# A change to a kernel

A Trainium2 kernel in raw Bass. Each change is traced through the code before it is run; then its result is given, and at the end why.

## The inputs

The reference program's inputs, by name, type and shape:

~~~text
x: float32 [64, 128, 256]
ctx_1024: float32 [64, 128, 256]
mask_BxS2_ik0: int32 [64, 128]
g_xattn: float32 [1]
g_ffn: float32 [1]
L0_xattn_Wq: float32 [256, 256]
L0_xattn_bq: float32 [256]
L0_xattn_Wk: float32 [256, 256]
L0_xattn_bk: float32 [256]
L0_xattn_Wv: float32 [256, 256]
L0_xattn_bv: float32 [256]
L0_ffn_Wg: float32 [8, 256]
L0_ffn_W1: float32 [8, 512, 256]
L0_ffn_W2: float32 [8, 256, 512]
L0_ffn_W3: float32 [8, 512, 256]
~~~

## The kernel

This version passes the check below. Parts that the changes do not touch are left out, as marked.

~~~python
from contextlib import ExitStack
import numpy as np
import concourse.bass as bass
from concourse import mybir
F32 = mybir.dt.float32
BF16 = mybir.dt.bfloat16
FP16 = mybir.dt.float16
F32R = mybir.dt.float32r
I32 = mybir.dt.int32
U32 = mybir.dt.uint32
ALU = mybir.AluOpType
ACT = mybir.ActivationFunctionType
# ... lines 13 to 17 left out
GB = 4
GT = GB * P
KD = D // P
VW = 32
EPS = 1e-5
MASKED = float(2 ** 30)
# ... lines 24 to 26 left out
ROW = D + E
RG = 32
TILES = HEADS * RG // P
MASK_ROW, MAX_ROW = 1, RG - 1
A_K, B_K = RG - 1, RG
MAGIC = 1597463007.0
Q_SENT, K_SENT = 16 * 4, 16 * 5
LN_OPS = 16
ROUNDS = 10
DVE_CUTS, ACT_CUTS = 3, 3
# ... lines 37 to 43 stand in the diff
OT_AT = 2
R_AT, ST_AT = P, 2 * P
class Batch:
    def __init__(self, k, s, total):
        self.k, self.s, self.total = k + s // 8, s % 8, total
    def back(self, n):
        return Batch(self.k, self.s - n, self.total)
    @property
    def ok(self):
        return 0 <= 8 * self.k + self.s < self.total
    def times(self, n, more=0):
        return self.k * (8 * n) + (self.s * n + more)
# ... lines 56 to 64 left out
    def group(self):
        return Group(self.k, self.s // GB, self.total // GB)
class Group:
    def __init__(self, k, p, total):
        self.k, self.p, self.total = k + p // 2, p % 2, total
    def on(self, n):
        return Group(self.k, self.p + n, self.total)
    @property
    def ok(self):
        return 0 <= 2 * self.k + self.p < self.total
    def times(self, n, more=0):
        return self.k * (2 * n) + (self.p * n + more)
    def turn(self, n, more=0):
        return self.k * n + more
    @property
    def tok(self):
        return self.k * (2 * GT) + self.p * GT
    @property
    def tile(self):
        return self.k * (2 * P) + self.p * P
# ... lines 85 to 94 left out
def attention(nc, ctx, w, x, ctx_t, mask, g_x, wq, bq, wk, bk, wv, bv, wg_t, out, rows, scores_t,
              mask_bias):
    n_tok = x.shape[0]
    NB = n_tok // P
    NG = NB // GB
    def sb(name, shape, dt=F32):
        return ctx.enter_context(nc.sbuf_tensor(name, shape, dt))
    def sem(name):
        return ctx.enter_context(nc.semaphore(name))
    def bank(name, dt=F32):
        return ctx.enter_context(nc.psum_tensor(name, [P, 512], dt))
# ... lines 106 to 113 left out
    mask_nat = sb("mask_nat", [NB, P], I32)
    bias_nat = sb("bias_nat", [NB, P])
    x_in = [sb(f"x_in{p}", [P, GB, D]) for p in range(2)]
    c_t = sb("c_t", [P, KD, GT])
    c_hi = [sb(f"c_hi{p}", [P, KD, GT], F32R) for p in range(2)]
    c_lo = [sb(f"c_lo{p}", [P, KD, GT], F32R) for p in range(2)]
# ... lines 120 to 125 left out
    q_st = [sb(f"q_st{p}", [P, TILES, GT]) for p in range(2)]
# ... lines 127 to 152 left out
    b_ps = [bank(f"b_ps{i}") for i in range(2)]
# ... lines 154 to 157 left out
    s_wq, s_wk, s_wv, s_misc = sem("s_wq"), sem("s_wk"), sem("s_wv"), sem("s_misc")
    s_ones, s_zero, s_rows1 = sem("s_ones"), sem("s_zero"), sem("s_rows1")
    s_bias, s_bias_st, s_gx = sem("s_bias"), sem("s_bias_st"), sem("s_gx")
# ... lines 161 to 163 left out
    xh_done, ch_done, cl_done = sem("xh_done"), sem("ch_done"), sem("cl_done")
    s_mv1, s_ln1, s_xn = sem("s_mv1"), sem("s_ln1"), sem("s_xn")
    s_st1 = sem("s_st1")
    f_done = sem("f_done")
    f_free = [sem(f"f_free{i}") for i in range(2)]
    q_done, k_done = sem("q_done"), sem("k_done")
# ... lines 170 to 187 left out
    ln2_last, n_act, n_dve = sem("ln2_last"), sem("n_act"), sem("n_dve")
    xt_last, xo_act, xo_dve = sem("xt_last"), sem("xo_act"), sem("xo_dve")
    expert_of, row_of = sb("expert_of", [E, P]), sb("row_of", [VW, P])
    def steps(eng, step):
        for g in range(NG):
            for j in range(GB):
                step(eng, Batch(g // 2, 4 * (g % 2) + j, NB))
    def batch(n):
        return Batch(n // 8, n % 8, NB)
    def group(n):
# ... lines 198 to 203 stand in the diff
        return scores_all[:, bass.ds(g.tile, P)]
# ... lines 205 to 213 stand in the diff
            def load_const(dst, src, ready):
                sp.dma_start(dst, src).then_inc(ready, 16)
            def square(m):
                return m.rearrange("(k p) n -> p k n", p=P)
            def over_rows(v):
                return v.rearrange("(a n) -> a n", a=1).to_broadcast([P, v.shape[0]])
            def load_x(g):
                if g.ok:
                    wait(sp, s_xn, g.times(4, -4))
                    sp.dma_start(x_in[g.p][:], x[bass.ds(g.tok, GT), :].rearrange("(t p) d -> p t d", p=P)).then_inc(s_x[g.p], 16)
            def load_c(g):
                if g.ok:
                    wait(sp, cl_done, g.times(KD))
                    sp.dma_start(c_t[:], ctx_t[:, bass.ds(g.tok, GT)].rearrange("(k p) t -> p k t", p=P)).then_inc(s_c, 16)
            def load_mask(g):
                if g.ok:
                    wait(sp, f_free[1], g.times(4, -6))
# ... lines 231 to 233 left out
            def stack_q(g):
# ... lines 235 to 237 left out
                for m in range(KD):
                    sp.wait_ge(q_done, g.times(2, m + 1))
                    for s in range(2):
                        to, from_ = spread(q_st[g.p], q_val, m, s)
# ... lines 242 to 246 left out
            def stack_k(g):
                if not g.ok:
                    return
                if not first(g):
                    mask_row(g)
                for m in range(KD):
                    sp.wait_ge(k_done, g.times(2, m + 1))
# ... lines 254 to 260 left out
            def max_rows(b):
                if b.ok:
                    sp.wait_ge(neg_done, b.times(1, 1))
                    sp.dma_start(q_st[b.group.p][MAX_ROW:P:RG, :, b.j * P:(b.j + 1) * P], neg_m[b.s % 2][:]).then_inc(s_m[b.s % 2], 16)
# ... lines 265 to 269 left out
                if g.ok:
                    sp.wait_ge(st_out, g.times(1, 1))
                    sp.dma_start(rows[bass.ds(g.tok, GT), :].rearrange("(t p) d -> p t d", p=P), row[g.p]).then_inc(s_row[g.p], 16)
            load_x(Group(0, 0, NG))
            load_c(Group(0, 0, NG))
            load_const(mask_nat[:], mask, s_misc)
            load_x(Group(0, 1, NG))
            load_mask(Group(0, 0, NG))
            sp.wait_ge(s_ones, 4)
            for p in range(2):
# ... lines 280 to 288 stand in the diff
            load_const(gx_raw[:], over_rows(g_x), s_misc)
            for u in range(GB):
                load_const(wg_sb[:, :, u, :], square(wg_t), s_misc)
            def step(sp, b):
                g = b.group
                max_rows(b.back(1))
                if b.j == 0:
                    if first(g):
                        load_c(g.on(2))
                        load_x(g.on(2))
                        load_mask(g.on(2))
                    residual(g)
                if b.j == 1:
                    stack_k(g.on(1))
                    store_x2(g.on(-2))
                if b.j == 2:
                    stack_q(g.on(1))
                    store_rows(g.on(-3))
                    load_x(g.on(3))
                if b.j == 3:
                    load_c(g.on(3))
                    load_mask(g.on(3))
            steps(sp, step)
            max_rows(batch(NB - 1))
            store_x2(group(NG - 2))
            store_rows(group(NG - 3))
            store_x2(group(NG - 1))
            for p in range(2):
                sp.wait_ge(s_out[p], 16 * (NG // 2))
            sp.wait_ge(s_rows1, 16 * 2)
        @block.gpsimd
# ... lines 320 to 325 stand in the diff
                               pattern=[[-1, P]], channel_multiplier=1).then_inc(w["s_id"], 1)
            pool.memset(v_aug[0][:], 0.0).then_inc(s_zero, 1)
            def rsqrt(c, var, v, y, t):
                c.link(pool.tensor_scalar(v[:], var, EPS, None, ALU.add))
                c.link(pool.tensor_scalar(y[:].bitcast(I32), v[:].bitcast(I32), -0.5, MAGIC, ALU.mult, ALU.add))
                for _ in range(3):
                    c.link(pool.tensor_tensor(t[:], y[:], y[:], ALU.mult))
                    c.link(pool.tensor_tensor(t[:], t[:], v[:], ALU.mult))
                    c.link(pool.tensor_scalar(t[:], t[:], -0.5, 1.5, ALU.mult, ALU.add))
                    c.link(pool.tensor_tensor(y[:], y[:], t[:], ALU.mult))
            def scales(c, mv, v, y, t, nm):
                rsqrt(c, mv[:, :, 1], v, y, t)
                c.link(pool.tensor_tensor(t[:], mv[:, :, 0], y[:], ALU.mult))
                c.link(pool.tensor_scalar(nm[:], t[:], -1.0, None, ALU.mult))
# ... lines 340 to 350 left out
            def context_lo(g):
                if g.ok:
                    wait(pool, f_done, g.times(8, -8))
                    for k in range(KD):
                        pool.wait_ge(ch_done, g.times(KD, k + 1))
                        pool.tensor_tensor(c_lo[g.p][:, k, :], c_t[:, k, :], c_hi[g.p][:, k, :].bitcast(F32), ALU.subtract).then_inc(cl_done, 1)
            def add_rows(b):
                if b.ok:
# ... lines 359 to 363 left out
                        wait(pool, xn2_done, g.times(4, -4))
                    pool.tensor_tensor(x2[g.p][:, b.j, :], o_n[:], x_res[g.p][:, b.j, :], ALU.add).then_inc(x2_done, 1)
            def search_consts():
                c = Chain(pool, s_turn)
                c.link(pool.memset(in_turn[:], 1.0))
                c.link(pool.affine_select(out=in_turn[:], in_=in_turn[:], compare_op=ALU.is_ge, fill=0.0, base=0,
                                          pattern=[[-E, GB]], channel_multiplier=1))
                c.link(pool.affine_select(out=in_turn[:], in_=in_turn[:], compare_op=ALU.is_ge, fill=0.0, base=E - 1,
                                          pattern=[[E, GB]], channel_multiplier=-1))
                for i in range(CUTS):
# ... lines 374 to 383 stand in the diff
                if b.j == 1:
                    ln1(g.on(2))
                if b.j == 2:
                    context_lo(g.on(2))
                if b.j == 0:
                    ln2_scales(g.on(-2))
                if at_last(b, 0, 0):
                    search_consts()
            steps(pool, step)
            add_rows(batch(NB - 4))
            ln2_scales(group(NG - 2))
            add_rows(batch(NB - 3))
            add_rows(batch(NB - 2))
# ... lines 397 to 403 stand in the diff
                    act.activation(xn_hi[:, k, :], f_bank(g, k)[:], ACT.Copy).then_inc(xh_done, 1)
            def weights_hi(i, ready):
                act.wait_ge(ready, 32)
                act.activation(w_hi[i][:], w_raw[i][:], ACT.Copy).then_inc(wh_done, 1)
            def context_hi(g):
                if g.ok:
                    act.wait_ge(s_c, g.times(16, 16))
                    wait(act, f_done, g.times(8, -8))
                    for k in range(KD):
                        act.activation(c_hi[g.p][:, k, :], c_t[:, k, :], ACT.Copy).then_inc(ch_done, 1)
# ... lines 414 to 419 stand in the diff
                    act.activation(q_val[:, m, :], f_bank(g, 4 + m)[:], ACT.Identity, bias=bq_sb[:, m:m + 1]).then_inc(f_free[m], 1)
                    act.wait_ge(f_free[m], g.times(4, 3))
                    act.sem_inc(q_done, 1)
            def normalise(g, ts):
                if g.ok:
                    if first(g):
                        act.wait_ge(s_ln0, LAST_OPS)
                    else:
                        act.wait_ge(s_ln1, g.times(LN_OPS))
                    wait(act, f_done, g.times(8, -6))
                    act.wait_ge(s_x[g.p], g.turn(16, 16))
                    for t in ts:
                        act.activation(xn[:, t, :], x_in[g.p][:, t, :], ACT.Identity, bias=nm1[:, t:t + 1],
                                       scale=y1[:, t:t + 1]).then_inc(s_xn, 1)
            def exp(b, q, ps=b_ps):
# ... lines 435 to 469 left out
                act.dma_start(bias[:], v).then_inc((s_wk, s_wq, s_wv)[i], 16)
            load_weights(0, wk, bk_sb, bk)
            load_weights(1, wq, bq_sb, bq)
            load_weights(2, wv, bv_sb, bv.rearrange("(a n) -> a n", a=1).to_broadcast([P, D]))
            g = Group(0, 0, NG)
            context_hi(g)
            weights_hi(0, s_wk)
            weights_hi(1, s_wq)
            normalise(g, range(GB))
# ... lines 479 to 488 stand in the diff
                    xt2_copy(g.on(-3), b.j)
# ... lines 490 to 500 stand in the diff
                pv_copy(b.back(3))
                if b.j == 1:
                    router_out(g.on(-3))
                exp(b.back(2), 2)
                exp(b.back(2), 3)
# ... lines 506 to 512 stand in the diff
                if b.j == 3:
                    xn_t_out(g.on(2), 0)
                if at_last(b, 0, 2):
                    act.wait_ge(s_misc, 16 * 6)
                    act.activation(gx[:], gx_raw[:], ACT.Tanh).then_inc(s_gx, 1)
            def last_rows(ts):
                act.wait_ge(ln2_last, LAST_OPS)
                act.wait_ge(s_row[1], group(NG - 1).turn(16))
                for t in ts:
                    act.activation(row[1][:, t, 0:D], x2[1][:, t, :], ACT.Identity, bias=nm3[:, t:t + 1],
# ... lines 523 to 531 left out
            for q in range(4):
                exp(batch(NB - 2), q, b_ps if q < 2 else a_ps)
            router_out(group(NG - 3))
            pv_copy(batch(NB - 3))
            for q in range(4):
                exp(batch(NB - 1), q, b_ps if q < 2 else a_ps)
            pv_copy(batch(NB - 2))
            pv_copy(batch(NB - 1), f_ps)
            normalise2(group(NG - 2), range(GB))
            xt2_copy(group(NG - 2), 0, b_ps[1])
            xt2_copy(group(NG - 2), 1, a_ps[1])
            last_rows((0, 2))
            router_out(group(NG - 2))
            last_turned()
            router_out(group(NG - 1))
            act.wait_ge(s_const, CUTS)
            act.activation(sign_junk[:], nth[:], ACT.Sign).then_inc(w["s_sign"], 1)
# ... lines 549 to 556 stand in the diff
                dve.wait_ge(s_x[g.p], g.turn(16, 16))
                wait(dve, s_ln1, g.times(LN_OPS, -LN_OPS))
                for t in ts:
                    dve.bn_stats(stats1[:, t, :], x_in[g.p][:, t, :]).then_inc(s_st1, 1)
                dve.wait_ge(s_st1, g.times(4, ts[-1] + 1))
                for t in ts:
                    dve.bn_aggr(mv1[:, t, :], stats1[:, t, :]).then_inc(s_mv1, 1)
            def weights_rest(i):
                dve.wait_ge(wh_done, i + 1)
                dve.tensor_tensor(w_lo[i][:], w_raw[i][:], w_hi[i][:].bitcast(F32), ALU.subtract).then_inc(wl_done, 1)
            def xn_rest(g, k):
                if g.ok:
                    dve.wait_ge(xh_done, g.times(2, k + 1))
# ... lines 570 to 583 stand in the diff
                    dve.wait_ge(f_done, g.times(8, 7 + i))
                    if first(g):
                        dve.wait_ge(q_done, i + 1)
                    if i == 0:
                        wait(dve, pv_done, g.times(4, -4))
                    for t in range(2):
                        ins = dve.tensor_tensor(v_aug[g.p][:, 2 * i + t, :, 0:DH],
                                                f_bank(g, 6 + i)[:, t * D:(t + 1) * D].rearrange("p (h d) -> p h d", d=DH),
                                                bv_sb[:].rearrange("p (h d) -> p h d", d=DH), ALU.add)
                    ins.then_inc(f_free[i], 1)
# ... lines 594 to 611 left out
            def again():
                dve.wait_ge(w["s_id"], 2)
# ... lines 614 to 617 left out
            def of_turns():
# ... lines 619 to 621 left out
                dve.tensor_scalar(same_act[:], m_ps[:, R_AT:R_AT + P], -0.5, 0.0, ALU.mult, ALU.add).then_inc(s_same, 1)
                dve.tensor_scalar(off_expert[:], m_ps[:, R_AT:R_AT + P], 1.0, BIG, ALU.subtract, ALU.mult).then_inc(s_same, 1)
            folds = [0]
            def fold(v0, v1, u):
# ... lines 626 to 628 left out
                if u == 0:
                    dve.tensor_scalar(to, by_turn[:, v0:v1, 0, :], turn[:, 0:1], 0.0, ALU.mult, ALU.add).then_inc(s_fold, 1)
                else:
                    dve.scalar_tensor_tensor(out=to, in0=by_turn[:, v0:v1, u, :], scalar=turn[:, u:u + 1], in1=to,
                                             op0=ALU.mult, op1=ALU.add).then_inc(s_fold, 1)
# ... lines 634 to 637 left out
            def own_bounds():
# ... lines 639 to 641 left out
                c.link(dve.tensor_tensor(bcast[:], found, off_expert[:].unsqueeze(1).to_broadcast([P, 2, P]), ALU.add))
                c.link(dve.tensor_reduce(own_ends[:], bcast[:], AX_X, ALU.max))
            def first_cuts():
                c = Chain(dve, s_bound, 2)
                dve.tensor_scalar(low[0][:], own_ends[:, 1:2], -1.0, None, ALU.mult).then_inc(s_low, 1)
                dve.tensor_copy(cuts[:, SLOTS - 2:SLOTS - 1], own_ends[:, 0:1]).then_inc(s_top, 1)
                c.link(dve.tensor_tensor(span_[:], own_ends[:, 0:1], own_ends[:, 1:2], ALU.add))
                dve.wait_ge(s_const, CUTS + ROUNDS)
                c.link(dve.tensor_scalar(steps_[:], powers[:], span_[:, 0:1], None, ALU.mult))
                dve.wait_ge(s_low, 1)
                dve.tensor_scalar(cuts[:, 0:CUTS], nth[:], steps_[:, 0:1], low[0][:, 0:1], ALU.mult, ALU.add).then_inc(s_cut, 1)
# ... lines 653 to 660 left out
            def scale_out(b, ps=o_ps, to=o_n):
# ... lines 662 to 664 left out
                dve.tensor_scalar(rden_g[:], rden[:], gx[:, 0:1], None, ALU.mult).then_inc(rg_done, 1)
# ... lines 666 to 669 left out
                dve.tensor_tensor(to[:].rearrange("p (h d) -> p h d", d=DH), o[:, :, 0:DH],
                                  rden_g[:].unsqueeze(2).to_broadcast([P, HEADS, DH]), ALU.mult).then_inc(ot_out, 1)
# ... lines 672 to 680 left out
                dve.bn_aggr(mv2[g.p][:, b.j, :], stats2[:]).then_inc(mv2_done, 1)
            def scales_of(c, mean, var, v, y, t, nm):
                c.link(dve.tensor_scalar(v[:], var, EPS, None, ALU.add))
                c.link(dve.tensor_scalar(y[:].bitcast(I32), v[:].bitcast(I32), -0.5, MAGIC, ALU.mult, ALU.add))
                for _ in range(3):
                    c.link(dve.tensor_tensor(t[:], y[:], y[:], ALU.mult))
                    c.link(dve.scalar_tensor_tensor(out=t[:], in0=t[:], scalar=-0.5, in1=v[:], op0=ALU.mult, op1=ALU.mult))
                    c.link(dve.scalar_tensor_tensor(out=y[:], in0=t[:], scalar=1.5, in1=y[:], op0=ALU.add, op1=ALU.mult))
                c.link(dve.scalar_tensor_tensor(out=nm[:], in0=mean, scalar=-1.0, in1=y[:], op0=ALU.mult, op1=ALU.mult))
                assert c.n == LAST_OPS
# ... lines 691 to 728 stand in the diff
                scale_out(b.back(4))
# ... lines 730 to 741 stand in the diff
                    score_ends(b.group.on(-3))
                    row_scores(b.group.on(-3))
                if at_last(b, 0, 0):
                    again()
                if at_last(b, 0, 1):
                    of_turns()
                for u in range(GB):
                    if at_last(b, NG - 1, u):
                        dve.wait_ge(s_same, 4)
                        dve.wait_ge(r_out, NG - 4)
                        fold(0, NG // GB - 1, u)
            def add_last():
# ... lines 754 to 756 left out
                dve.tensor_tensor(x2[1][:, b.j, :], o_n_last[:], x_res[1][:, b.j, :], ALU.add).then_inc(x2_done, 1)
# ... lines 758 to 760 left out
            def last_rows(ts):
                dve.wait_ge(s_row[1], group(NG - 1).turn(16))
                for t in ts:
                    dve.tensor_scalar(row[1][:, t, 0:D], x2[1][:, t, :], y3[:, t:t + 1], nm3[:, t:t + 1], ALU.mult,
                                      ALU.add).then_inc(n_dve, 1)
# ... lines 766 to 787 left out
            divide(batch(NB - 1), b_ps[0])
            scale_out(batch(NB - 1), b_ps[0], o_n_last)
# ... lines 790 to 795 left out
            last_turned()
            fold_last(2)
            first_cuts()
            fold_last(3)
        @block.tensor
        def _(pe):
            def front(g, u):
                if not g.ok:
                    return
                i = u % 2
# ... lines 806 to 811 stand in the diff
                else:
                    pe.wait_ge(f_free[1 - i], g.times(4, (u - 1) // 2 + 1))
                if u < 2:
                    pe.wait_ge(s_xn, g.times(4, 4))
                    for t in range(GB):
                        mm = pe.transpose(ps[:, t * P:(t + 1) * P], xn[:, t, u * P:(u + 1) * P], ident[:])
                elif u < 6:
                    w_, hi, lo = (0, c_hi[g.p], c_lo[g.p]) if u < 4 else (1, xn_hi, xn_lo)
                    if first(g):
                        pe.wait_ge(wl_done, w_ + 1)
# ... lines 822 to 830 stand in the diff
                        mm = pe.matmul(ps[:], a[w_][:, k, cols], x_[:, k, :], start=(n == 0), stop=(n == len(passes_) - 1))
                else:
                    if first(g):
                        pe.wait_ge(wl_done, 3)
                    for t in range(2):
                        tok = slice((2 * (u - 6) + t) * P, (2 * (u - 6) + t + 1) * P)
                        passes_ = [(x_[g.p], a, k) for x_, a in ((c_hi, w_hi), (c_hi, w_lo), (c_lo, w_hi)) for k in range(KD)]
                        for n, (x_, a, k) in enumerate(passes_):
                            mm = pe.matmul(ps[:, t * D:(t + 1) * D], x_[:, k, tok], a[2][:, k, :], start=(n == 0), stop=(n == len(passes_) - 1))
                mm.then_inc(f_done, 1)
            def scores(b, x):
# ... lines 842 to 852 left out
                for t in range(TILES):
                    for i in range(2):
                        if b.ok:
                            r, tok = RG * (2 * x + i), slice(b.j * P, (b.j + 1) * P)
                            p = b.group.p
                            mm = pe.matmul(a_ps[i][:, t * P:(t + 1) * P], q_st[p][r:r + A_K, t, tok], k_st[p][r:r + A_K, t, tok],
# ... lines 859 to 861 left out
                    for i in range(2):
                        if back.ok:
                            r, tok = RG * (2 * (1 - x) + i), slice(back.j * P, (back.j + 1) * P)
                            p = back.group.p
                            mm = pe.matmul(b_ps[i][:, t * P:(t + 1) * P], k_st[p][r:r + B_K, t, tok], q_st[p][r:r + B_K, t, tok],
# ... lines 867 to 869 left out
            def values(b, q, back, ps=pv_ps):
                if not b.ok:
                    return
                if q == 0:
                    if b.j in (1, 2) and back.ok:
                        pe.wait_ge(xt2_out, back.times(2, b.j))
                    pe.wait_ge(f_free[1], b.group.times(4, 4))
                    pe.wait_ge(f_free[0], b.group.times(4, 4))
# ... lines 878 to 907 left out
            def turns(b):
                pe.wait_ge(s_turn, 3)
                pe.wait_ge(s_again, 2)
                pe.wait_ge(f_free[1], 4)
# ... lines 912 to 919 left out
            def max_t(b):
                use, g = b.back(1), b.group.on(-3)
                if use.ok:
                    if use.k + use.s == 0:
                        pe.wait_ge(f_free[1], 4)
# ... lines 925 to 949 left out
            def last_scores(b, x):
# ... lines 951 to 954 left out
                ps, p, tok = (b_ps, a_ps)[x], b.group.p, slice(b.j * P, (b.j + 1) * P)
                for t in range(TILES):
                    for i in range(2):
                        r = RG * (2 * (1 - x) + i)
                        mm = pe.matmul(ps[i][:, t * P:(t + 1) * P], k_st[p][r:r + B_K, t, tok], q_st[p][r:r + B_K, t, tok],
# ... lines 960 to 970 left out
                            mm.then_inc(xt_last, 1)
            def last_router():
                pe.wait_ge(r_out, NG - 1)
                for k in range(KD):
                    pe.wait_ge((xo_act, xo_dve)[k], 1)
                    for t in range(GB):
                        mm = pe.matmul(m_ps[VW * t:VW * (t + 1), R_AT:R_AT + P], wg_sb[:, k, :, :].rearrange("p u e -> p (u e)"), xn2_t[:, k, t * P:(t + 1) * P],
                                       start=(k == 0), stop=(k == KD - 1))
                mm.then_inc(r_done, 1)
# ... lines 980 to 989 stand in the diff
                g = b.group
                if at_last(b, 1, 3):
                    pe.wait_ge(s_vones, 2)
                if at_last(b, 3, 0):
# ... lines 994 to 1008 stand in the diff
                if b.j == 0:
                    xn2_back(g.on(-3), 1, b)
                if b.j == 1:
                    scores_back(g.on(-3), b)
                if at_last(b, 0, 1):
                    turns(b)
            steps(pe, step)
            edge = batch(NB)
            max_t(edge)
            pe.wait_ge(f_free[0], 4 * NG)
            pe.wait_ge(f_free[1], 4 * NG)
# ... lines 1020 to 1034 left out
            out_back(batch(NB - 1), b_ps[0])
            spread_ends()
            xn2_back(group(NG - 2), 0, None, b_ps[1])
# ... lines 1038 to 1047 left out
def choose_and_run(nc, ctx, w, rows, scores_t, g_f, w1_t, w3_t, w2_t, out):
# ... lines 1049 to 1054 left out
    NG = n_tok // GT
# ... lines 1056 to 1061 left out
    def sb(name, shape, dt=F32):
        return ctx.enter_context(nc.sbuf_tensor(name, shape, dt))
    def sem(name):
        return ctx.enter_context(nc.semaphore(name))
# ... lines 1066 to 1086 left out
    before, tile_diff, from_last = sb("before", [TP, TP], FP16), sb("tile_diff", [TP, TP], FP16), sb("from_last", [TP, TP], FP16)
# ... lines 1088 to 1165 left out
    def gpsimd(pool):
# ... lines 1167 to 1186 left out
        c.link(pool.tensor_scalar(before[:], less_before[:], -1.0, 0.0, ALU.mult, ALU.add))
# ... lines 1188 to 1194 left out
        c.link(pool.tensor_tensor(tile_diff[:], tile_diff[:], from_last[:], ALU.subtract))
# ... lines 1196 to 1216 left out
        def add(e):
# ... lines 1218 to 1220 left out
            for st in range(ST):
                pool.wait_ge(y_out, ST * e + st + 1)
                pool.indirect_dma_start(out[:, :], bass.IndirectOffsetOnAxis(ap=idx_add[e % 2][:, st:st + 1], axis=0),
                                        y[st][:], None, compute_op=ALU.add).then_inc(s_add[st], 16)
        gather(0, range(HT))
        gather(1, range(HT))
        for e in range(E):
            add(e)
# ... lines 1229 to 1301 left out
    def vector(dve):
        def count_(r):
            dve.wait_ge(s_cut, r + 1)
            for n in range(DVE_CUTS):
                at = CUTS * r + n
                dve.tensor_scalar(junk_d[:, n, :], sc[:], cuts[:, at:at + 1], -float(GT // 2), ALU.is_ge, ALU.add,
                                  accum_out=cnt_d[:, n:n + 1]).then_inc(s_cnt_d, 1)
        def top(r):
# ... lines 1310 to 1316 left out
            if r == 2:
                dve.wait_ge(s_top, 3)
                dve.tensor_scalar(neg_top[:], top_all[:], -1.0, None, ALU.mult).then_inc(s_top, 1)
# ... lines 1320 to 1324 left out
        def next_base(r):
            if r == ROUNDS - 1:
                return
            if r > 0:
                dve.scalar_tensor_tensor(out=low[r % 2][:], in0=passes[:, r - 1:r], scalar=steps[:, r - 1:r], in1=low[1 - r % 2][:],
                                         op0=ALU.mult, op1=ALU.add).then_inc(s_low, 1)
                dve.wait_ge(s_low, r + 1)
            dve.tensor_scalar(base[:], nth[:], steps[:, r + 1:r + 2], low[r % 2][:, 0:1], ALU.mult, ALU.add).then_inc(s_base, 1)
        def decide(r):
            dve.wait_ge(s_tot, r + 1)
            dve.tensor_scalar(ge[:, CUTS * r:CUTS * (r + 1)], tot_ps[:, 0:CUTS], float(CAP - n_tok // 2), 0.0, ALU.is_ge, ALU.add,
                              accum_out=passes[:, r:r + 1]).then_inc(s_ge, 1)
            dve.wait_ge(s_ge, r + 1)
            if r < ROUNDS - 1:
                dve.wait_ge(s_base, r + 1)
                dve.scalar_tensor_tensor(out=cuts[:, CUTS * (r + 1):CUTS * (r + 2)], in0=steps[:, r:r + 1].to_broadcast([P, CUTS]),
                                         scalar=passes[:, r:r + 1], in1=base[:], op0=ALU.mult, op1=ALU.add).then_inc(s_cut, 1)
# ... lines 1342 to 1348 left out
        dve.scalar_tensor_tensor(out=failed[:], in0=ge[:], scalar=BIG, in1=cuts[:], op0=ALU.mult, op1=ALU.add).then_inc(s_out, 1)
        dve.tensor_scalar(passed_[:], ge[:], 1.0, BIG, ALU.subtract, ALU.mult).then_inc(s_out, 1)
        dve.wait_ge(s_out, 2)
        dve.tensor_tensor(passed_[:], passed_[:], cuts[:], ALU.add).then_inc(s_out, 1)
# ... lines 1353 to 1357 left out
        dve.tensor_tensor(by_pair[:], pair[:].unsqueeze(2).to_broadcast([P, EP, 2]),
                          lo_hi[:].unsqueeze(1).to_broadcast([P, EP, 2]), ALU.mult).then_inc(s_pair, 1)
# ... lines 1360 to 1363 left out
        def rank_tied(a):
            dve.tensor_scalar(above[:, a, :], ts[:, a, :], th[:, a, 1:2], 0.0, ALU.is_gt, ALU.add,
                              accum_out=n_above[:, a:a + 1]).then_inc(s_above, 1)
            dve.wait_ge(s_above, a + 1)
            dve.scalar_tensor_tensor(out=tied[:, a, :], in0=ts[:, a, :], scalar=th[:, a, 0:1], in1=above[:, a, :],
                                     op0=ALU.is_ge, op1=ALU.subtract).then_inc(s_tied, 1)
            dve.wait_ge(s_tied, a + 1)
            dve.tensor_tensor_scan(place[:, a, :], ones_h[:], tied[:, a, :], 0.0, ALU.mult, ALU.add).then_inc(s_place, 1)
        def choose(a):
            dve.wait_ge(s_left, a + 1)
            dve.scalar_tensor_tensor(out=chosen[:, a, :], in0=place[:, a, :], scalar=mat_ps[a][0:TP, LEFT_AT:LEFT_AT + 1],
                                     in1=tied[:, a, :], op0=ALU.is_le, op1=ALU.mult).then_inc(s_taken, 1)
            dve.wait_ge(s_taken, a + 1)
            dve.tensor_tensor(chosen[:, a, :], chosen[:, a, :], above[:, a, :], ALU.add).then_inc(s_chosen, 1)
            dve.wait_ge(s_chosen, a + 1)
            dve.tensor_tensor_scan(count[:, a, :], ones_h[:], chosen[:, a, :], 0.0, ALU.mult, ALU.add).then_inc(s_count, 1)
# ... lines 1380 to 1384 left out
        def positions(e, sts):
            if e < E:
                for st in sts:
# ... lines 1388 to 1391 left out
                    dve.tensor_scalar(cnt_junk[n % 2][:], g[:, 0:P], slot_of[:, st:st + 1], g[:, P:P + 1],
                                      ALU.is_le, ALU.add, accum_out=pos[:, n:n + 1]).then_inc(s_pos, 1)
# ... lines 1394 to 1404 left out
        def weights_lo(e, i):
            if e < E:
# ... lines 1407 to 1411 left out
                dve.tensor_tensor(w_lo[e % 2][i][:], raw_w[e % 2][i][:], w_hi[e % 2][i][:].bitcast(F32), ALU.subtract).then_inc(w_lo_done, 1)
        def tokens_lo(e, i):
            if e < E:
# ... lines 1415 to 1418 left out
                dve.tensor_tensor(x_lo[e % 2][:, k, cols], t_ps[i % 2][:, 0:SPAN], x_hi[e % 2][:, k, cols].bitcast(F32),
                                  ALU.subtract).then_inc(t_out, 1)
# ... lines 1421 to 1426 left out
        def weights(e):
# ... lines 1428 to 1432 left out
            dve.tensor_scalar(weight[e % 2][:], e_s[:], inv[:, 0:1], gf[:, 0:1], ALU.mult, ALU.mult).then_inc(s_wt, 1)
        def gate(e, n):
            dve.wait_ge(h3_done, HID * e + n + 1)
            dve.wait_ge(silu_done, HID * e + n + 1)
            dve.tensor_tensor(act_h[n % 4][:], act_h[n % 4][:], h3_ps[n % 2][:, 0:SPAN], ALU.mult).then_inc(gate_done, 1)
        def product_lo(e, n):
# ... lines 1439 to 1441 left out
            dve.tensor_tensor(hid_lo[n // FT][:, n % FT, :], act_h[n % 4][:], hid_hi[n // FT][:, n % FT, :].bitcast(F32),
                              ALU.subtract).then_inc(hid_lo_done, 1)
# ... lines 1444 to 1659 left out
def build(nc, x, ctx_t, mask, g_x, g_f, wq, bq, wk, bk, wv, bv, wg_t, w1_t, w3_t, w2_t, out):
# ... lines 1661 to 1664 left out
    with ExitStack() as whole:
        w = {"ident": whole.enter_context(nc.sbuf_tensor("ident", [P, P], F32)),
             "sc": whole.enter_context(nc.sbuf_tensor("sc", [P, n_tok // CHUNKS], F32)),
             "rm": whole.enter_context(nc.sbuf_tensor("rm", [P, 2, n_tok // GT], F32)),
             "nth": whole.enter_context(nc.sbuf_tensor("nth", [P, CUTS], F32)),
             "powers": whole.enter_context(nc.sbuf_tensor("powers", [P, ROUNDS], F32)),
             "steps": whole.enter_context(nc.sbuf_tensor("steps", [P, ROUNDS], F32)),
             "cuts": whole.enter_context(nc.sbuf_tensor("cuts", [P, SLOTS], F32)),
             "low": [whole.enter_context(nc.sbuf_tensor(f"low{i}", [P, 1], F32)) for i in range(2)],
             "ends": whole.enter_context(nc.sbuf_tensor("ends", [P, 2], F32)),
             "same": whole.enter_context(nc.sbuf_tensor("same", [P, P], FP16)),
             "same_act": whole.enter_context(nc.sbuf_tensor("same_act", [P, P], FP16)),
             "xg": [whole.enter_context(nc.sbuf_tensor(f"xg{p}", [P, n_tok // E // P, ROW], F32)) for p in range(2)],
             "s_id": whole.enter_context(nc.semaphore("s_id")),
             "s_ends": whole.enter_context(nc.semaphore("s_ends")),
             "s_cut": whole.enter_context(nc.semaphore("s_cut")),
             "s_low": whole.enter_context(nc.semaphore("s_low")),
             "s_top": whole.enter_context(nc.semaphore("s_top")),
             "s_sign": whole.enter_context(nc.semaphore("s_sign")),
             "s_scr": whole.enter_context(nc.semaphore("s_scr")),
             "s_row": [whole.enter_context(nc.semaphore(f"s_row{p}")) for p in range(2)],
             "rm_done": whole.enter_context(nc.semaphore("rm_done")),
# ... lines 1687 to 1730 left out
~~~

## The check

Each version is built for the chip and then run in the instruction-level simulator with its race detector on. The run must end, and the outputs must be finite and agree with the reference within bounds. A version can fail by a data race, a semaphore race, a deadlock, NaN or inf, wrong values, a read of memory that it has not written, or a refusal by the build. The simulator fills memory that was never written with NaN and refuses most reads of bytes that still belong to an earlier tile.

## Change 1, to the kernel above

~~~diff
--- before.py
+++ after.py
@@ -37,7 +37,7 @@
 CUTS = DVE_CUTS + ACT_CUTS
 SLOTS = CUTS * ROUNDS + 2
 SEEN = 14
-WARM = 20
+WARM = 34
 LAST_OPS = 12
 CHUNKS = P // E
 BIG = 1e30
@@ -198,6 +198,8 @@
         return Group(n // 2, n % 2, NG)
     def first(g):
         return 2 * g.k + g.p == 0
+    def second(g):
+        return 2 * g.k + g.p == 1
     def at_last(b, g, j):
         return 2 * b.group.k + b.group.p == g and b.j == j
     def scores_of(g):
@@ -205,9 +207,9 @@
     def f_bank(g, u):
         if first(g):
             return (f_ps, m_ps, a_ps[0], a_ps[1], b_ps[0], b_ps[1], pv_ps, o_ps)[u]
+        if second(g) and u < 2:
+            return b_ps[u]
         return f_ps
-    def f_place(g, u):
-        return (2, 3, 0, 1, 4, 5, 6, 7)[u] if first(g) else u
     with nc.Block() as block:
         @block.sync
         def _(sp):
@@ -280,9 +282,9 @@
                 load_const(k_st[p][MAX_ROW:P:RG, :, :], q_st[p][MAX_ROW:P:RG, :, :], s_rows1)
             sp.wait_ge(s_bias, 1)
             sp.dma_start(mask_bias.rearrange("a (b s) -> (a b) s", s=P), bias_nat[:]).then_inc(s_bias_st, 16)
-            load_c(Group(0, 1, NG))
             sp.wait_ge(s_bias_st, 16)
             mask_row(Group(0, 0, NG))
+            load_c(Group(0, 1, NG))
             stack_k(Group(0, 0, NG))
             stack_q(Group(0, 0, NG))
             load_mask(Group(0, 1, NG))
@@ -320,6 +322,7 @@
         def _(pool):
             for p in range(2):
                 pool.memset(k_st[p][:], 0.0).then_inc(s_ones, 1)
+            pool.memset(q_st[1][:], 1.0).then_inc(s_ones, 1)
             pool.memset(ident[:], 0.0).then_inc(w["s_id"], 1)
             pool.wait_ge(w["s_id"], 1)
             pool.affine_select(out=ident[:], in_=ident[:], compare_op=ALU.not_equal, fill=1.0, base=0,
@@ -374,10 +377,9 @@
                     pool.memset(nth[:, i:i + 1], i + 1.0).then_inc(s_const, 1)
                 for r in range(ROUNDS):
                     pool.memset(powers[:, r:r + 1], (1.0 + 2.0 ** -20) / float(CUTS + 1) ** (r + 1)).then_inc(s_const, 1)
-            context_lo(Group(0, 0, NG))
             ln1(Group(0, 1, NG))
+            context_lo(Group(0, 1, NG))
             pool.memset(v_aug[1][:], 0.0).then_inc(s_zero, 1)
-            context_lo(Group(0, 1, NG))
             def step(pool, b):
                 g = b.group
                 add_rows(b.back(4))
@@ -397,7 +399,7 @@
         @block.scalar
         def _(act):
             def f_wait(g, u):
-                act.wait_ge(f_done, g.times(8, f_place(g, u) + 1))
+                act.wait_ge(f_done, g.times(8, u + 1))
             def xn_t_out(g, k):
                 if g.ok:
                     f_wait(g, k)
@@ -414,6 +416,8 @@
             def q_out(g, m):
                 if g.ok:
                     f_wait(g, 4 + m)
+                    if first(g):
+                        act.wait_ge(k_done, m + 1)
                     if m == 0:
                         last = g.on(-1)
                         wait(act, s_q[last.p], last.turn(Q_SENT, Q_SENT))
@@ -479,10 +483,12 @@
             weights_hi(2, s_wv)
             for k in range(KD):
                 xn_t_out(g, k)
-            normalise(Group(0, 1, NG), range(GB))
+            context_hi(Group(0, 1, NG))
             for m in range(KD):
                 q_out(g, m)
-            context_hi(Group(0, 1, NG))
+            normalise(Group(0, 1, NG), range(GB))
+            for k in range(KD):
+                xn_t_out(Group(0, 1, NG), k)
             def step(act, b):
                 g, f = b.group, b.group.on(1)
                 if b.j < 2:
@@ -490,11 +496,11 @@
                 exp(b.back(2), 0)
                 negate(b.back(1))
                 exp(b.back(2), 1)
-                if b.j == 0:
-                    if first(g):
-                        xn_t_out(f, 0)
+                if b.j == 0 and not first(g):
                     xn_t_out(f, 1)
-                if b.j == 2:
+                if b.j == 1 and first(g):
+                    q_out(f, 0)
+                if b.j == 2 and not first(g):
                     q_out(f, 1)
                 if b.j == 3:
                     normalise2(g.on(-2), (2, 3))
@@ -506,7 +512,7 @@
                 if b.j == 0:
                     context_hi(g.on(2))
                 if b.j == 1:
-                    q_out(f, 0)
+                    q_out(f, 1 if first(g) else 0)
                     normalise2(g.on(-2), (0, 1))
                 if b.j == 2:
                     normalise(g.on(2), range(GB))
@@ -549,8 +555,7 @@
         @block.vector
         def _(dve):
             dve.memset(warm[:], 0.0).then_inc(s_warm, 1)
-            for p in range(2):
-                dve.memset(q_st[p][:], 1.0).then_inc(s_ones, 1)
+            dve.memset(q_st[0][:], 1.0).then_inc(s_ones, 1)
             def stats(g, ts):
                 if not g.ok:
                     return
@@ -570,14 +575,14 @@
                     dve.tensor_tensor(xn_lo[:, k, :], f_bank(g, k)[:], xn_hi[:, k, :].bitcast(F32), ALU.subtract).then_inc(f_free[k], 1)
             def make_k(g, m):
                 if g.ok:
-                    dve.wait_ge(f_done, g.times(8, f_place(g, 2 + m) + 1))
+                    dve.wait_ge(f_done, g.times(8, 3 + m))
                     dve.wait_ge(s_mask[g.p], g.turn(16, 16))
                     if m == 0:
                         last = g.on(-1)
                         wait(dve, s_k[last.p], last.turn(K_SENT, K_SENT))
                     dve.scalar_tensor_tensor(out=k_val[:, m, :], in0=f_bank(g, 2 + m)[:], scalar=bk_sb[:, m:m + 1],
                                              in1=mask_b[g.p][:], op0=ALU.add, op1=ALU.mult).then_inc(f_free[m], 1)
-                    dve.wait_ge(f_free[m], g.times(4, 1 if first(g) else 2))
+                    dve.wait_ge(f_free[m], g.times(4, 2))
                     dve.sem_inc(k_done, 1)
             def make_v(g, i):
                 if g.ok:
@@ -691,38 +696,47 @@
             def v_ones(p):
                 dve.wait_ge(s_zero, p + 1)
                 dve.memset(v_aug[p][:, :, :, DH:DH + 1], 1.0).then_inc(s_vones, 1)
+            def first_context_lo():
+                for k in range(KD):
+                    dve.wait_ge(ch_done, k + 1)
+                    dve.tensor_tensor(c_lo[0][:, k, :], c_t[:, k, :], c_hi[0][:, k, :].bitcast(F32), ALU.subtract).then_inc(cl_done, 1)
             g = Group(0, 0, NG)
+            dve.wait_ge(s_misc, 16)
+            dve.tensor_scalar(bias_nat[:], mask_nat[:], -1.0, MASKED, ALU.add, ALU.mult).then_inc(s_bias, 1)
             stats(g, range(GB))
             dve.wait_ge(s_mv1, GB)
             scales_of(Chain(dve, s_ln0), mv1[:, :, 0], mv1[:, :, 1], v1, y1, t1, nm1)
-            dve.wait_ge(s_misc, 16)
-            dve.tensor_scalar(bias_nat[:], mask_nat[:], -1.0, MASKED, ALU.add, ALU.mult).then_inc(s_bias, 1)
+            first_context_lo()
             weights_rest(0)
             stats(Group(0, 1, NG), range(GB))
             weights_rest(1)
+            for k in range(KD):
+                xn_rest(g, k)
             for m in range(KD):
                 make_k(g, m)
-            for k in range(KD):
-                xn_rest(g, k)
             weights_rest(2)
             v_ones(0)
             dve.wait_ge(s_wv, 32)
             for i in range(2):
                 make_v(g, i)
-            v_ones(1)
+            for k in range(KD):
+                xn_rest(Group(0, 1, NG), k)
             def step(dve, b):
                 f = b.group.on(1)
                 if at_last(b, 1, 0):
                     dve.wait_ge(s_gx, 1)
                 maximum(b, 0)
                 maximum(b, 1)
-                if b.j == 0:
-                    if first(b.group):
-                        xn_rest(f, 0)
+                if b.j == 0 and not first(b.group):
                     xn_rest(f, 1)
-                if b.j == 1:
+                if b.j == 0 and first(b.group):
+                    make_k(f, 0)
+                if b.j == 1 and not first(b.group):
                     make_k(f, 1)
-                if b.j == 3:
+                if b.j == 2 and first(b.group):
+                    v_ones(1)
+                    make_v(f, 0)
+                if b.j == 3 and not first(b.group):
                     make_v(f, 1)
                 divide(b.back(4))
                 row_stats(b.back(5))
@@ -730,12 +744,12 @@
                 maximum(b, 2)
                 maximum(b, 3)
                 if b.j == 0:
-                    make_k(f, 0)
+                    make_k(f, 1 if first(b.group) else 0)
                     stats(b.group.on(2), (0, 1))
                 if b.j == 1:
                     stats(b.group.on(2), (2, 3))
                 if b.j == 2:
-                    make_v(f, 0)
+                    make_v(f, 1 if first(b.group) else 0)
                 if b.j == 3:
                     xn_rest(b.group.on(2), 0)
                 if b.j == 1:
@@ -806,6 +820,8 @@
                 ps = f_bank(g, u)
                 if first(g):
                     pass
+                elif second(g) and u < 2:
+                    pe.wait_ge(q_done, KD)
                 elif u == 0:
                     wait(pe, f_free[0], g.times(4))
                     wait(pe, f_free[1], g.times(4))
@@ -822,9 +838,8 @@
                     if u < 4:
                         pe.wait_ge(cl_done, g.times(KD, KD))
                     else:
-                        turned = 2 if first(g) else 1
-                        pe.wait_ge(f_free[0], g.times(4, turned))
-                        pe.wait_ge(f_free[1], g.times(4, turned))
+                        pe.wait_ge(f_free[0], g.times(4, 1))
+                        pe.wait_ge(f_free[1], g.times(4, 1))
                     cols = slice(i * P, (i + 1) * P)
                     passes_ = [(a, x_, k) for a, x_ in ((w_hi, hi), (w_lo, hi), (w_hi, lo)) for k in range(KD)]
                     for n, (a, x_, k) in enumerate(passes_):
@@ -980,10 +995,11 @@
             pe.wait_ge(s_warm, 1)
             for n in range(WARM):
                 pe.matmul(pv_ps[:], warm[:, 0:P], warm[:], start=True, stop=True)
-            for u in (2, 3, 0, 1, 4, 5, 6, 7):
-                if u == 0:
-                    pe.wait_ge(w["s_id"], 2)
+            pe.wait_ge(w["s_id"], 2)
+            for u in range(8):
                 front(Group(0, 0, NG), u)
+            for u in range(KD):
+                front(Group(0, 1, NG), u)
             pe.wait_ge(s_rows1, 16 * 2)
             pe.wait_ge(s_vones, 1)
             def step(pe, b):
@@ -994,15 +1010,19 @@
                     pe.wait_ge(s_misc, 16 * 6)
                 scores(b, 0)
                 max_t(b)
-                if b.j == 0 and first(g):
-                    front(g.on(1), 0)
-                front(g.on(1), 2 * b.j + 1)
+                if not first(g):
+                    front(g.on(1), 2 * b.j + 1)
+                elif b.j < 3:
+                    front(g.on(1), 2 * b.j + 2)
                 for q in range(4):
                     values(b.back(3), q, g.on(-3))
                 if b.j == 1:
                     router(g.on(-3), b)
                 scores(b, 1)
-                front(*((g.on(1), 2 * b.j + 2) if b.j < 3 else (g.on(2), 0)))
+                if b.j == 3:
+                    front(g.on(2), 0)
+                else:
+                    front(g.on(1), 2 * b.j + (3 if first(g) else 2))
                 out_back(b.back(3))
                 if b.j == 3:
                     xn2_back(g.on(-2), 0, b)
~~~

### Trace

1. Hunks in order.
- `WARM` 20 to 34: more matmuls into `pv_ps`.
- `second(g)` added; group 1 takes `b_ps[u]` for u=0,1; `f_place` removed.
- SP: `load_c(Group(0, 1, NG))` moves behind `mask_row(Group(0, 0, NG))`.
- Pool: gains the `q_st[1]` memset, loses `context_lo` of group 0; the `v_aug[1]` memset moves last.
- ACT: `f_wait` uses u+1; `q_out` of group 0 waits on `k_done`; prologue and first-group steps are reordered.
- DVE: only `q_st[0]` memset; `make_k` waits `3 + m` and `f_free` 2; `first_context_lo` added; prologue and steps reordered.
- PE: fronts of group 0 run 0..7, then group 1's 0 and 1; first-group steps carry u=2..7.

2. Numbering of `f_done`. Group 0 now gives u=0..7 the values 1..8. Group 1 gives 9, 10 in the prologue; step 0 issues `2*0+2`=2 and 3 (11, 12), step 1 issues 4, 5 (13, 14), step 2 issues 6, 7 (15, 16). Step 3 skips `elif b.j < 3` and issues `front(g.on(2), 0)`, 17. So u+1 holds everywhere, and `make_k` at `g.times(8, 3 + m)` matches u=2,3. Group 1 of the steady form begins with `front(g.on(1), 1)`, 18. The sequence is whole.

3. Counts on `f_free[m]`. Group 0: `xn_rest` 1, `make_k` 2, `q_out` 3, `make_v` 4. Can ACT's 3 come before DVE's 2, since the q fronts need only `f_free` 1? `if first(g): act.wait_ge(k_done, m + 1)` closes that: `k_done` is raised only after `f_free[m]` reaches 2. `make_v` follows `q_done` i+1, which follows 3. The removed `turned` value 2 becomes 1, which is now `xn_rest` itself, so u=4 still sees both `xn_lo` halves.

4. `load_mask` waits `f_free[1]` at `g.times(4, -6)`: for group 2 that is 2. Count 2 is now `make_k(g0, 1)`, the last reader of `mask_b[0]`. The order is right.

5. Bank `b_ps` for group 1. Group 0's u=4,5 sit there and ACT reads them in `q_out`. PE's `pe.wait_ge(q_done, KD)` with KD=2 comes after both reads (f_free 3, then `sem_inc`). Then `s_xn` 8 requires `normalise` of group 1. ACT reads `b_ps[k]` at `f_done` 9, 10; DVE follows by `xh_done` 3, 4. Could scores overwrite `b_ps` too soon? Step 0's front u=2 waits `f_free[1]` >= 5 and u=3 waits `f_free[0]` >= 6, so both `xn_rest` reads are done before step 1. The definition of `back` is left out, but `b_ps` scores need the max row of an earlier batch, sent by `max_rows(b.back(1))` after `neg_done`, so batch 0 cannot enter `b_ps` during step 0.

6. Bank `f_ps`. Group 0's u=0 is read by ACT and then by `xn_rest(g0, 0)`. Group 1's first use is u=2, whose wait `f_free[1]` >= 4+1 comes from a later DVE instruction than that read, with `f_free[1]` 4 and `q_done` in between. Later: u=3 needs `f_free[0]` 6 (`make_k` 0), u=4 `f_free[1]` 6, u=5 `f_free[0]` 7 (`q_out` 0), u=6 `f_free[1]` 7, u=7 `f_free[0]` 8 (`make_v` 0), group 2 u=0 both 8. Each single-bank read is finished before the next write.

7. Does step order on DVE and ACT meet these waits without a cycle? Step 0: PE scores(0,0), u=2; DVE two maxima, `make_k(f, 0)`; PE scores(0,1), u=3; DVE two maxima, `make_k(f, 1)`. Step 1: PE scores, `max_t` of batch 0, u=4; ACT `negate` and then `q_out(f, 0)`; PE u=5; ACT `q_out(f, 1)`. Step 2: u=6, `make_v(f, 0)`, u=7, `make_v(f, 1)`. Step 3: u=0 of group 2, then ACT `xn_t_out(g.on(2), 0)` and DVE `xn_rest`. Every wait has its producer earlier in this order.

8. Prologue cycle? ACT: `context_hi(g0)`, weights 0 and 1, `normalise(g0)`, weights 2, two `xn_t_out`, `context_hi(g1)` at `s_c` 32, `q_out`. SP issues `load_c(g1)` after `s_ones` 4, `s_bias`, `s_bias_st`, `mask_row`, and `cl_done` 2; none depends on `q_out` as far as printed (the body of `mask_row` is left out). DVE raises `s_bias` right after its memset on `s_misc` 16, SP's third load. `first_context_lo` needs `ch_done` 1, 2, ACT's first work. DVE then passes `stats(g1)` before `xn_rest(g0)`, so Pool's `ln1(g1)` gets its statistics; `normalise(g1)` at `s_ln1` 16 then frees PE's group 1 u=0. PE's g0 u=6 needs `wl_done` 3, which DVE gives after `make_k`. `make_v(g0)` needs `q_done`, ACT's next item. No loop appears.

9. `cl_done` now has two incrementing engines. Can Pool's increments meet the wait for 2? Pool waits `ch_done` 3, which follows `s_c` 32, which follows SP's wait for `cl_done` 2. DVE's two are therefore first, and 4 then means group 1. `c_t` is overwritten only after ACT (through `ch_done`) and DVE have read it.

10. `xn`, `xn_hi`, `xn_lo` reuse. `normalise(g1)` waits `f_done` 8-6=2: with the new order that is exactly both transposes of group 0. `xn_t_out(g1, 0)` writes `xn_hi` at `f_done` 9, after q fronts 5, 6; `xn_lo` follows through `xh_done`. For group 2, `f_done` 10 and 17 play these parts. `c_hi[0]` is rewritten at `f_done` 8, after group 0's v fronts.

11. `s_ones`: Pool gives 3, DVE 1, total 4 as SP waits. Both `q_st` tensors are filled with 1.0 before SP touches them. The Pool operand is SBUF fp32, legal for it.

12. `v_aug[1]`: Pool memsets after `context_lo(g1)` (`s_zero` 2). DVE's `v_ones(1)` waits 2 and stands before `make_v(f, 0)` in step 2. Is `s_vones` 2 due at PE before this? `at_last(b, 1, 3)` is step 7, first use of batch 4's values. It arrives well ahead.

13. Pool lost `context_lo(g0)` ahead of `ln1(g1)`; the wait lost is `ch_done` 2, raised by ACT before `normalise(g0)`, so it never protected `y1`. The lines of `ln1` that do are left out. `first_context_lo` has two full-partition SBUF inputs, one start quadrant, and the same form as `weights_rest`: no hang of the kind the Trainium skill's VectorE page describes.

14. `bias_nat` moved ahead: reads `mask_nat` after `s_misc` 16; later `s_misc` loads are issued only after `s_bias`. `WARM` matmuls into `pv_ps` precede u=6 on the same PE, and the Trainium skill's TensorE page has matmuls complete in program order.

15. No fault was found. The riskiest new access is the transpose of group 1 into `b_ps`, closed by `pe.wait_ge(q_done, KD)` in front and by `f_free[1]` 5 and `f_free[0]` 6 behind. The mixed order on `f_free[m]` is closed by the new `k_done` wait. The left-out waits of `mask_row`, `ln1` and `scores` remain as doubt. The forecast is a pass.

Verdict before the run: it passes the check (chance of passing: 85 in 100).

### Result

The version passed the check. It also gave the right result on a Trainium2 chip.

## Why change 1 passed

A near version failed with a semaphore race:

~~~text
SemaphoreRace: Activation (I-1987) increments semaphore 135:f_free0 from 2 to 3 and is not ordered after DVE (I-3616)'s wait for it >= 2, which can be met by DVE (I-3614) (incremented it to 2) and also by this update: on hardware the wait may pass after either.
~~~

From that version to this one:

~~~diff
--- before.py
+++ after.py
@@ -283,7 +283,7 @@
             sp.wait_ge(s_bias, 1)
             sp.dma_start(mask_bias.rearrange("a (b s) -> (a b) s", s=P), bias_nat[:]).then_inc(s_bias_st, 16)
-            load_c(Group(0, 1, NG))
             sp.wait_ge(s_bias_st, 16)
             mask_row(Group(0, 0, NG))
+            load_c(Group(0, 1, NG))
             stack_k(Group(0, 0, NG))
             stack_q(Group(0, 0, NG))
@@ -417,4 +417,6 @@
                 if g.ok:
                     f_wait(g, 4 + m)
+                    if first(g):
+                        act.wait_ge(k_done, m + 1)
                     if m == 0:
                         last = g.on(-1)
~~~

The place most easily broken is `f_free[0]` and `f_free[1]` in group 0. DVE and ACT both raise them: `xn_rest` 1, `make_k` 2, `q_out` 3. `make_k` then runs `dve.wait_ge(f_free[m], g.times(4, 2))` before `dve.sem_inc(k_done, 1)`. The change lowers the PE wait before `front` u=4 and u=5 to `g.times(4, 1)`, which `xn_rest` alone meets, so the q fronts no longer imply that `make_k` is done.

The near version lacks `act.wait_ge(k_done, m + 1)`. The other hunk only moves SP's `load_c(Group(0, 1, NG))` behind `mask_row`; the moved line itself raises no `f_free` count. There ACT's increment of `f_free0` from 2 to 3 is not ordered after DVE's wait for 2, as the message says: either update can meet it. With the line, ACT's increment follows `k_done` m+1, raised only after that wait passed.

The kernel before the change had no such line and needed none. `make_k` raised the count to 1 and waited for it, `xn_rest` raised it to 2 later on DVE, and PE's `turned` of 2 held u=4 and u=5 until then. The rule, that an increment which could also meet a wait must be ordered after it or after the increments that the wait counted, fits the message. No chip run of the near version is shown; this version gave the right result there.

The trace in hindsight. The forecast was right. Step 3 decided it: it found that the q fronts need only `f_free` 1, and closed the hole with the `k_done` wait, the line the near version lacks. Steps 5, 8 and 13 rest partly on left-out lines (`back` in `scores`, the body of `mask_row`, `ln1`); the pass settles those doubts for the simulator, and the chip gave the right result.

To carry over. When a reordering lowers a PE wait on a count that two other engines raise, check that the later engine's increment is still ordered after the earlier engine's own wait on that count, or after the increments which that wait counts.
